# A change to a kernel

A Trainium2 kernel in raw Bass. Each change is traced through the code before it is run; then its result is given, and at the end why.

## The inputs

From the reference program:

~~~python
kernel_name = 'mk_metaformer_d2_conv_nchw2048_r4_70dbf0'
~~~

The reference program's inputs, by name, type and shape:

~~~text
x: float32 [4, 512, 16, 16]
L0_conv_w1: float32 [64, 512]
L0_conv_b1: float32 [64]
L0_conv_w2: float32 [64, 512]
L0_conv_b2: float32 [64]
L0_conv_w3: float32 [512, 512]
L0_conv_b3: float32 [512]
L0_conv_alpha: float32 [1]
L0_ffn_ln_weight: float32 [512]
L0_ffn_router_weight: float32 [512, 16]
L0_ffn_gate_up_proj: float32 [16, 512, 2048]
L0_ffn_down_proj: float32 [16, 1024, 512]
L0_ffn_shared_gate_w: float32 [512, 1024]
L0_ffn_shared_up_w: float32 [512, 1024]
L0_ffn_shared_down_w: float32 [1024, 512]
L1_conv_W: float32 [512, 512, 9, 1]
L1_conv_b: float32 [512]
L1_ffn_w1: float32 [1408, 512]
L1_ffn_w2: float32 [1408, 512]
L1_ffn_w3: float32 [512, 1408]
~~~

## The kernel

This version passes the check below. Parts that the changes do not touch are left out, as marked.

~~~python
from contextlib import ExitStack
import numpy as np
import concourse.bass as bass
from concourse import mybir
from concourse.alu_op_type import AluOpType as ALU
FP32 = mybir.dt.float32
BF16 = mybir.dt.bfloat16
U32 = mybir.dt.uint32
F16 = mybir.dt.float16
F8 = mybir.dt.float8e4
ACT = mybir.ActivationFunctionType
AX = mybir.AxisListType
P = 128
BATCH, C, IMH, IMW = 4, 512, 16, 16
SP = IMH * IMW
TOK = BATCH * SP
NT = TOK // P
KC = C // P
D = 64
EXPERTS, TOPK = 16, 4
FF = 1024
# ... lines 22 to 36 left out
FH = FF // P
PIECE = 2048
PIECES = 6
RING = 3
# ... lines 41 to 65 left out
def attention_and_routing(nc, io, keep):
    ctx = ExitStack()
    with ctx:
# ... lines 69 to 78 left out
        xn_cm = sb("xn_cm", [P, KC, TOK])
        w12 = sb("w12", [P, KC, 2 * D])
        w3 = sb("w3", [P, KC, C])
        b12 = sb("b12", [D, 2])
        b3 = sb("b3", [P, C])
        part = sb("part", [P, C])
# ... lines 85 to 90 left out
        e12 = sb("e12", [D, 2, 2, SP])
        nmax = sb("nmax", [P, NT])
        prob = sb("prob", [P, 2, SP])
        psum_row = sb("psum_row", [P, NT])
        gain = sb("gain", [P, NT])
        prob_t = sb("prob_t", [P, 2, SP])
# ... lines 97 to 114 left out
        before = sb("before", [P, NT, EXPERTS])
# ... lines 116 to 138 left out
        pe_ = bank("pe_")
# ... lines 140 to 186 left out
        def _(sp):
            for n in range(BATCH):
                sp.dma_start(x_cm[:, :, n * SP:(n + 1) * SP],
# ... lines 190 to 192 left out
                sp.dma_start(weights[:, i, :].rearrange("p (k m) -> p k m", m=io[name].shape[1]),
                             io[name].rearrange("(k p) m -> p k m", p=P)).then_inc(last_in[i], 16)
            sp.wait_ge(x_turned, NT)
            for j in range(2):
                for dst, src in gate_up_piece(raw[:, j, :], j, *shared_sources(io)[0:2]):
                    sp.dma_start(dst, src).then_inc(first_in, 16)
            sp.wait_ge(first_in, 4 * 16)
        @block.gpsimd
        def _(pool):
            pool.memset(ident[:, :], 0.0).then_inc(pool_step, 1)
            pool.memset(ones[:, :], 1.0).then_inc(pool_step, 1)
            pool.wait_ge(pool_step, 2)
            pool.affine_select(out=ident[:, :], in_=ident[:, :], compare_op=ALU.not_equal, fill=1.0,
                               base=0, pattern=[[-1, P]], channel_multiplier=1).then_inc(const_ready, 1)
            pool.affine_select(out=upper[:, :], in_=ones[:, :], compare_op=ALU.is_gt, fill=0.0,
                               base=0, pattern=[[1, P]], channel_multiplier=-1).then_inc(const_ready, 1)
            pool.iota(expert_ids[:, :], pattern=[[1, EXPERTS]], base=0, channel_multiplier=0,
                      allow_small_or_imprecise_dtypes=True).then_inc(const_ready, 1)
            pool.iota(base[:, :], pattern=[[CAP, EXPERTS]], base=0, channel_multiplier=0,
                      allow_small_or_imprecise_dtypes=True).then_inc(const_ready, 1)
            pool.iota(token_ids[:, :], pattern=[[P, NT]], base=0, channel_multiplier=1,
                      allow_small_or_imprecise_dtypes=True).then_inc(const_ready, 1)
            pool.iota(places[:, :], pattern=[[1, SLOT_COLS]], base=0, channel_multiplier=0,
                      allow_small_or_imprecise_dtypes=True).then_inc(const_ready, 1)
            pool.wait_ge(abs_added, 1)
            nc.gpsimd.partition_all_reduce(abs_all[:, :], abs_sum[:, :], P, bass.bass_isa.ReduceOp.add).then_inc(abs_summed, 1)
            pool.wait_ge(scale_ready, 1)
            for i in range(2):
                nc.gpsimd.tensor_scalar(weights[:, i, :], weights[:, i, :], w_scale[:, i:i + 1], ROUND,
                                        ALU.mult, ALU.add).then_inc(rounded, 1)
        @block.scalar
        def _(act):
            act.dma_start(w12[:, :, 0:D], io["w1t"].rearrange("(k p) m -> p k m", p=P)).then_inc(w_in, 16)
            act.dma_start(w12[:, :, D:2 * D], io["w2t"].rearrange("(k p) m -> p k m", p=P)).then_inc(w_in, 16)
            act.dma_start(b12[:, 0:1], io["b1"].rearrange("(a b) -> a b", b=1)).then_inc(w_in, 16)
            act.dma_start(b12[:, 1:2], io["b2"].rearrange("(a b) -> a b", b=1)).then_inc(w_in, 16)
            act.dma_start(w3[:, :, :], io["w3t"].rearrange("(k p) m -> p k m", p=P)).then_inc(w_in, 16)
            act.dma_start(b3[:, :], io["b3"].rearrange("(a b) -> a b", a=1).to_broadcast([P, C])).then_inc(w_in, 16)
            act.dma_start(alpha[:, :], io["alpha"].rearrange("(a b) -> a b", a=1).to_broadcast([P, 1])).then_inc(w_in, 16)
            act.dma_start(lnw[:, :], io["lnw"].rearrange("(a b) -> a b", a=1).to_broadcast([P, C])).then_inc(w_in, 16)
            act.dma_start(router[:, :, :], io["router"].rearrange("(k p) m -> p k m", p=P)).then_inc(w_in, 16)
            for t in range(NT):
                act.wait_ge(x_turned, t + 1)
                nc.scalar.copy(x_tm[:, t, :], pa[t % 2][:, :]).then_inc(x_kept, 1)
            def xn_copy(t):
                act.wait_ge(xn_turned, t + 1)
                nc.scalar.copy(xn_cm[:, :, t * P:(t + 1) * P],
                               pb[t % 2][:, :].rearrange("p (k m) -> p k m", k=KC)).then_inc(xn_cm_ready, 1)
            def relu(n):
                act.wait_ge(e_summed, n + 1)
# ... lines 243 to 249 stand in the diff
                if s >= 2:
                    act.wait_ge(prob_turned, s - 1)
                nc.scalar.activation(prob[:, s % 2, :], ps[:, 0:SP], ACT.Exp,
                                     bias=nmax[:, s:s + 1], accum_out=psum_row[:, s:s + 1]).then_inc(prob_ready, 1)
            def sum_abs(j):
                i, part = divmod(j, ABS_PARTS)
                n = KC * W1 // ABS_PARTS
                if part == 0:
                    act.wait_ge(last_in[i], 16)
                if j:
                    act.wait_ge(abs_ready, j)
                nc.scalar.activation(abs_w[:, 0:n], weights[:, i, part * n:(part + 1) * n], ACT.Abs,
                                     accum_out=abs_part[:, i, part:part + 1]).then_inc(abs_ready, 1)
            def make_ternary(i, count):
                act.wait_ge(cut, count)
                nc.scalar.activation(ternary[:, i, :], weights[:, i, :], ACT.Copy, bias=-ROUND, saturate=False)
            def zn_copy(t):
                act.wait_ge(zn_turned, t + 1)
                if t >= 2:
                    act.wait_ge(routed, t - 1)
                nc.scalar.copy(zn_cm[:, t % 2, :, :],
                               zn_bank(t)[:, :].rearrange("p (k m) -> p k m", k=KC)).then_inc(zn_cm_ready, 1)
            for t in FIRST:
                xn_copy(t)
            act.wait_ge(w_in, 9 * 16)
            relu(0)
            exp(0)
            for s in range(NT):
                if s + 1 < NT:
                    if (s + 1) % 2 == 0:
                        relu((s + 1) // 2)
                    exp(s + 1)
                if s < ABS_TILES:
                    for j in range(s * 3 * ABS_PARTS // ABS_TILES, (s + 1) * 3 * ABS_PARTS // ABS_TILES):
                        sum_abs(j)
                if s >= 6:
                    zn_copy(2 * (s - 6))
                act.wait_ge(prob_turned, s + 1)
                if s >= 2:
                    act.wait_ge(mixed, s - 1)
                nc.scalar.copy(prob_t[:, s % 2, :], pt[:, 0:SP]).then_inc(prob_t_ready, 1)
                if s == 0:
                    for t in REST:
                        xn_copy(t)
                if s >= 6:
                    zn_copy(2 * (s - 6) + 1)
            make_ternary(2, 1)
            for t in REST:
                zn_copy(t)
            make_ternary(0, 2)
            act.wait_ge(shifted_ready, 2)
            nc.scalar.activation(elog[:, :, :], elog[:, :, :], ACT.Exp).then_inc(elog_ready, 1)
            nc.scalar.activation(etop[:, :, :], etop[:, :, :], ACT.Exp).then_inc(elog_ready, 1)
            make_ternary(1, 3)
        @block.tensor
        def _(pe):
            pe.wait_ge(const_ready, 2)
            for t in range(NT):
                if t % 2 == 0:
                    pe.wait_ge(x_in[t // 2], 16)
                if t >= 2:
                    pe.wait_ge(x_kept, t - 1)
                for k in range(KC):
                    mm = nc.tensor.transpose(pa[t % 2][:, k * P:(k + 1) * P], x_cm[:, k, t * P:(t + 1) * P],
                                             ident[:, :])
                mm.then_inc(x_turned, 1)
            def turn_xn(t):
                pe.wait_ge(xn_ready, t + 1)
                if t >= 2:
                    pe.wait_ge(xn_cm_ready, t - 1)
                for k in range(KC):
                    mm = nc.tensor.transpose(pb[t % 2][:, k * P:(k + 1) * P], xn_tm[:, t, k * P:(k + 1) * P],
                                             ident[:, :])
                mm.then_inc(xn_turned, 1)
            def reduce(n):
# ... lines 325 to 334 stand in the diff
                pe.wait_ge(e_ready, 2 * n + 2)
                if s >= 1:
                    pe.wait_ge(prob_ready, s)
                nc.tensor.matmul(ps[:, 0:SP], e12[:, n % 2, 0, i * P:(i + 1) * P], e12[:, n % 2, 1, :],
                                 start=True, stop=True).then_inc(scored, 1)
            def assemble(s):
                if s >= 2:
                    pe.wait_ge(w3_added, s - 1)
                else:
                    pe.wait_ge(x_kept, NT)
                for k in range(KC):
                    mm = nc.tensor.matmul(pa[s % 2][:, :], xn_cm[:, k, s * P:(s + 1) * P], w3[:, k, :],
                                          start=(k == 0), stop=(k == KC - 1))
                mm.then_inc(w3_summed, 1)
            def turn_prob(s):
                pe.wait_ge(prob_ready, s + 1)
                if s >= 1:
                    pe.wait_ge(prob_t_ready, s)
                for j in range(2):
                    mm = nc.tensor.transpose(pt[:, j * P:(j + 1) * P], prob[:, s % 2, j * P:(j + 1) * P], ident[:, :])
                mm.then_inc(prob_turned, 1)
            def mix(s):
                pe.wait_ge(prob_t_ready, s + 1)
                if s >= 2:
                    pe.wait_ge(x1_ready, s - 1)
                else:
                    pe.wait_ge(xn_cm_ready, NT)
                for j in range(2):
                    mm = nc.tensor.matmul(pb[s % 2][:, :], prob_t[:, s % 2, j * P:(j + 1) * P],
                                          xn_tm[:, s // 2 * 2 + j, :], start=(j == 0), stop=(j == 1))
                mm.then_inc(mixed, 1)
            def turn_zn(t):
                pe.wait_ge(zn_ready, t + 1)
                if 1 <= t < GROUP:
                    pe.wait_ge(zn_cm_ready, t)
                for k in range(KC):
                    mm = nc.tensor.transpose(zn_bank(t)[:, k * P:(k + 1) * P], zn(t)[:, k * P:(k + 1) * P], ident[:, :])
                mm.then_inc(zn_turned, 1)
            def route(t):
                pe.wait_ge(zn_cm_ready, t + 1)
                if t == 0:
                    pe.wait_ge(e_ready, 2 * BATCH)
                for k in range(KC):
                    mm = nc.tensor.matmul(pe_[:, t * EXPERTS:(t + 1) * EXPERTS], zn_cm[:, t % 2, k, :], router[:, k, :],
                                          start=(k == 0), stop=(k == KC - 1))
                mm.then_inc(routed, 1)
            for t in FIRST:
                turn_xn(t)
            pe.wait_ge(w_in, 9 * 16)
            reduce(0)
# ... lines 385 to 419 left out
        def _(dve):
# ... lines 421 to 443 left out
            def row_max(s):
                dve.wait_ge(scored, s + 1)
                V.tensor_reduce(nmax[:, s:s + 1], ps[:, 0:SP], AX.X, ALU.max,
# ... lines 447 to 512 left out
            link(V.tensor_copy(logits[:, :, :], pe_[:, 0:NT * EXPERTS].rearrange("p (t e) -> p t e", e=EXPERTS)))
# ... lines 514 to 572 left out
def experts(nc, io, keep):
    ctx = ExitStack()
    with ctx:
# ... lines 576 to 585 left out
        w_hi = sb("w_hi", [P, RING, PIECE], F16)
        w_lo = sb("w_lo", [P, RING, PIECE], F16)
# ... lines 588 to 601 left out
        h_hi = sb("h_hi", [P, FH, HALF], F16)
        h_lo = sb("h_lo", [P, FH, HALF], F16)
        y_sb = sb("y_sb", [P, 3, C])
        third = sb("third", [P, KC, THIRD])
        got = sb("got", [P, BACK_RING, C])
        conv, bias = got[:, 0:KC, :], got[0:1, KC, :]
        conv_hi, conv_lo = keep["conv_hi"], keep["conv_lo"]
        bias_hi, bias_lo = keep["bias_hi"], keep["bias_lo"]
        mv, rstd = keep["scan_mv"], keep["scan_rstd"]
        st = sb("st", [P, NT, 6])
        scratch = sb("scratch2", [P, 2 * NT])
        gate_ps = [bank("gate_ps0"), bank("gate_ps1")]
        up_ps = [bank("up_ps0"), bank("up_ps1")]
        y_ps = [bank(f"y_ps{j}") for j in range(4)]
        turn_ps = [gate_ps[0], up_ps[0], gate_ps[1], up_ps[1]]
        third_ps = y_ps[2][:, 0:KC * THIRD].rearrange("p (k n) -> p k n", k=KC)
        raw_in = [sem(f"raw_in{j}") for j in range(RING)]
        hi_ready = sem("hi_ready")
        split_ready = sem("split_ready")
        half_summed = sem("half_summed")
        z_hi_ready = sem("z_hi_ready")
        z_ready = sem("z_ready")
        tokens_out = [sem(f"tokens_out{j}") for j in range(Z_RING)]
        x_in = sem("x_in")
        listed = sem("listed")
        placed = sem("placed")
        list_summed = sem("list_summed")
        ids_ready = sem("ids_ready")
        rows_in = sem("rows_in")
        rows_turned = sem("rows_turned")
        x_hi_ready = sem("x_hi_ready")
        x_lo_ready = sem("x_lo_ready")
        gu_summed = sem("gu_summed")
        silu_ready = sem("silu_ready")
        hid_ready = sem("hid_ready")
        h_hi_ready = sem("h_hi_ready")
        h_ready = sem("h_ready")
        y_summed = sem("y_summed")
        third_summed = sem("third_summed")
        third_ready = sem("third_ready")
        y_taken = sem("y_taken")
        y_out = sem("y_out")
        y_free = sem("y_free")
        got_in = [sem(f"got_in{j}") for j in range(BACK_RING)]
        added = sem("added")
        conv_in = sem("conv_in")
        conv_hi_ready = sem("conv_hi_ready")
        dve_step = sem("dve_step2")
        block = ctx.enter_context(nc.Block())
        ROUTED = tiles_of(CAP)
        SHARED = tiles_of(HALF)
# ... lines 653 to 659 stand in the diff
            return eng.value_load(rounds[0:1, 0:1], min_val=1, max_val=MAX_ROUNDS)
        @block.sync
        def _(sp):
            def load(U, j, sources):
                slot = j % RING
                sp.wait_ge(split_ready, U * (2 * PIECES) + (2 * j + 2))
                for dst, src in sources:
                    sp.dma_start(dst, src).then_inc(raw_in[slot], 16)
            def pieces(U, gate, up, down, first, last):
                for j in range(first, last):
                    if j < 4:
                        load(U, j, gate_up_piece(raw[j % RING], j, gate, up))
                    else:
                        v = down_view(raw[j % RING])
                        k = (j - 4) * DOWN_K
                        load(U, j, [(v[:, 0:2, :], down[:, k:k + 2, :]), (v[:, 2:4, :], down[:, k + 2:k + 4, :])])
            def turn_rows(j, source, w):
                sp.dma_start(x16[:, :, j * P:j * P + w], source, transpose=True).then_inc(x_in, 16)
            shared = shared_sources(io)
            for j in range(2):
                sp.sem_inc(raw_in[j], 32)
            pieces(0, *shared, 2, PIECES)
            sp.dma_start(conv, io["conv_w"].rearrange("(k p) m -> p k m", p=P)).then_inc(conv_in, 16)
            sp.dma_start(bias, io["conv_b"].rearrange("(a b) -> a b", a=1)).then_inc(conv_in, 16)
            n = rounds_of(sp)
            with sp.Fori(0, n) as r:
                with sp.Fori(0, EXPERTS) as e:
                    gu = io["gate_up"][bass.ds(e, 1), :, :].rearrange("o (k p) f -> p (o k) f", p=P)
# ... lines 688 to 708 stand in the diff
                pool.wait_ge(x_in, u * (16 * len(ROUTED)))
                pool.nop(nofuse=True)
                nc.gpsimd.tensor_copy(slot_ids[:, :], lists[:, bass.ds(u * UNIT_COLS, UNIT_COLS)]).then_inc(ids_ready, 1)
                pool.wait_ge(ids_ready, u + 1)
                pool.nop(nofuse=True)
                for j, w in enumerate(ROUTED):
                    pool.indirect_dma_start(
                        out=rows16[0:w, j, :], out_offset=None, in_=io["tokens"],
                        in_offset=bass.IndirectOffsetOnAxis(ap=slot_ids[0:w, j:j + 1], axis=0)).then_inc(rows_in, 16)
            def store(u):
                pool.wait_ge(y_taken, u + 2)
                base = u * CAP
                pool.dma_start(io["slot_y"][bass.ds(base, 2 * P), :].rearrange("(j p) c -> p j c", p=P),
                               y_sb[:, 0:2, :]).then_inc(y_out, 16)
                pool.dma_start(io["slot_y"][bass.ds(base + 2 * P, CAP - 2 * P), :],
                               y_sb[0:CAP - 2 * P, 2, :]).then_inc(y_out, 16)
                pool.wait_ge(y_out, u * 32 + 32)
                pool.sem_inc(y_free, 1)
            def bring_back(source):
                for i in range(NT * TOPK):
                    k, t = divmod(i, NT)
                    if i >= BACK_RING:
                        pool.wait_ge(added, i - BACK_RING + 1)
                    pool.indirect_dma_start(
                        out=got[:, i % BACK_RING, :], out_offset=None, in_=source,
                        in_offset=bass.IndirectOffsetOnAxis(ap=slots[:, t, k:k + 1], axis=0)).then_inc(got_in[i % BACK_RING], 16)
            pool.sem_inc(y_free, 1)
            for t in range(NT):
                pool.wait_ge(z_ready, t + 1)
                pool.dma_start(io["tokens"][t * P:(t + 1) * P, :],
                               z16[:, t % Z_RING, :, :].rearrange("p h c -> p (h c)")).then_inc(tokens_out[t % Z_RING], 16)
            for j in range(Z_RING):
                pool.wait_ge(tokens_out[j], 16 * (NT // Z_RING))
            pool.wait_ge(listed, 1)
            gather(0)
            n = rounds_of(pool)
            with pool.Fori(0, n * EXPERTS) as u:
                gather(u + 1)
                store(u)
            pool.wait_ge(rows_in, n * (EXPERTS * 48) + 48)
            pool.nop(nofuse=True)
            with pool.If(n < 2):
                bring_back(io["slot_y"][0:ROUND_SLOTS, :])
            with pool.Else():
                bring_back(io["slot_y"])
        @block.scalar
        def _(act):
            S = nc.scalar
            def hi(U, j, part):
                act.wait_ge(raw_in[j % RING], (U * (PIECES // RING) + j // RING) * 32 + 32)
                if j == 0:
                    act.wait_ge(gu_summed, U * FH)
                elif j == 1:
                    act.wait_ge(half_summed, U)
                elif j == 2:
                    act.wait_ge(y_summed, U)
                else:
                    act.wait_ge(gu_summed, U * FH + 2 * (j - 2))
                c = slice(part * PIECE // 2, (part + 1) * PIECE // 2)
                S.mul(w_hi[:, j % RING, c], raw[j % RING][:, c], W_SCALE).then_inc(hi_ready, 1)
            def hidden(U, m, n):
                act.wait_ge(gu_summed, U * FH + m + 1)
                S.activation(gated[:, m % 2, 0:n], gate_ps[m % 2][:, 0:n], ACT.Silu, scale=1.0 / W_SCALE).then_inc(silu_ready, 1)
                act.wait_ge(hid_ready, U * FH + m + 1 + 2)
                S.copy(h_hi[:, m, 0:n], hid[:, m % 2, 0:n]).then_inc(h_hi_ready, 1)
            def turn(i, n):
                for k in range(KC):
                    act.wait_ge(rows_turned, i * KC + k + 1)
                    S.copy(x_hi[:, k, 0:n], turn_ps[k][:, 0:n]).then_inc(x_hi_ready, 1)
            def take(u):
                act.wait_ge(y_summed, u + 2)
                act.wait_ge(y_free, u + 1)
                for j in range(2):
                    S.mul(y_sb[:, j, :], y_ps[j][:, :], 1.0 / W_SCALE)
                S.copy(y_sb[0:THIRD, 2, :], y_ps[3][0:THIRD, :]).then_inc(y_taken, 1)
            def take_third(u):
                act.wait_ge(third_summed, u + 1)
                S.mul(third[:, :, :], third_ps, 1.0 / W_SCALE).then_inc(third_ready, 1)
            def z_high(t):
                if t >= Z_RING:
# ... lines 789 to 801 stand in the diff
            unit(0, HALF, lambda m: [z_high(t) for t in SPLIT_BESIDE.get(m, ())])
# ... lines 803 to 815 stand in the diff
            unit(last, HALF)
        @block.vector
        def _(dve):
            V = nc.vector
            done = [0]
            def step(ins):
                done[0] += 1
                ins.then_inc(dve_step, 1)
            def link(ins):
                done[0] += 1
                ins.then_inc(dve_step, 1)
                dve.wait_ge(dve_step, done[0])
            def lo(U, j, part):
                dve.wait_ge(hi_ready, U * (2 * PIECES) + (2 * j + part + 1))
                c = slice(part * PIECE // 2, (part + 1) * PIECE // 2)
                V.scalar_tensor_tensor(w_lo[:, j % RING, c], raw[j % RING][:, c], W_SCALE, w_hi[:, j % RING, c],
                                       ALU.mult, ALU.subtract).then_inc(split_ready, 1)
            def hidden(U, m, n):
                dve.wait_ge(silu_ready, U * FH + m + 1)
                V.scalar_tensor_tensor(hid[:, m % 2, 0:n], up_ps[m % 2][:, 0:n], 1.0 / W_SCALE, gated[:, m % 2, 0:n],
                                       ALU.mult, ALU.mult).then_inc(hid_ready, 1)
                dve.wait_ge(h_hi_ready, U * FH + m + 1)
                V.tensor_tensor(h_lo[:, m, 0:n], hid[:, m % 2, 0:n], h_hi[:, m, 0:n],
                                ALU.subtract).then_inc(h_ready, 1)
            def turn(i, n):
                for k in range(KC):
                    dve.wait_ge(x_hi_ready, i * KC + k + 1)
                    V.tensor_tensor(x_lo[:, k, 0:n], turn_ps[k][:, 0:n], x_hi[:, k, 0:n],
                                    ALU.subtract).then_inc(x_lo_ready, 1)
            def add_shared():
                dve.wait_ge(y_summed, 1)
                for t in range(len(SHARED)):
# ... lines 848 to 858 stand in the diff
                if k:
                    dve.wait_ge(added, i - NT + 1)
                V.scalar_tensor_tensor(x_tm[:, t, :], got[:, i % BACK_RING, :], aff[:, t, k:k + 1], x_tm[:, t, :],
                                       ALU.mult, ALU.add).then_inc(added, 1)
            def beside_last(m):
                for i in range(3 * (m - 1), 3 * m):
                    if i >= 0:
                        add_back(i)
            def find_places():
                flat = slots[:, :, :].rearrange("p t k -> p (t k)")
                step(V.tensor_copy(place16[:, :], places[:, :]))
                link(V.tensor_copy(at[:, 0, :], flat))
                link(V.tensor_scalar(at[:, 1, :], at[:, 0, :], 1.0 / CAP, 0.5 / CAP - 0.5, ALU.mult, ALU.add))
                link(V.tensor_scalar(at[:, 1, :], at[:, 1, :], ROUND, None, ALU.add))
                link(V.tensor_scalar(at[:, 1, :], at[:, 1, :], -ROUND, None, ALU.add))
                link(V.scalar_tensor_tensor(at[:, 0, :], at[:, 1, :], float(UNIT_COLS * P - CAP), at[:, 0, :],
                                            ALU.mult, ALU.add))
                link(V.tensor_copy(at_int[:, 1, :], at[:, 0, :]))
                step(V.tensor_scalar(at_int[:, 0, :], at_int[:, 1, :], P - 1, None, ALU.bitwise_and))
                link(V.tensor_scalar(at_int[:, 1, :], at_int[:, 1, :], P.bit_length() - 1, None, ALU.logical_shift_right))
                link(V.tensor_copy(at[:, :, :], at_int[:, :, :]))
            def mark(first, last):
                for i in range(first, last):
                    V.tensor_scalar(at_row[:, i, :], place16[:, 0:P], at[:, 0, i:i + 1], None, ALU.is_equal)
                    ins = V.tensor_scalar(at_col[:, i, :], place16[:, :], at[:, 1, i:i + 1],
                                          token_ids[:, i // TOPK:i // TOPK + 1], ALU.is_equal, ALU.mult)
                ins.then_inc(placed, 1)
            def beside_first(m):
                if m < MARKS - 1:
                    mark((m + 1) * MARK, (m + 2) * MARK)
                for t in SPLIT_BESIDE.get(m, ()):
                    dve.wait_ge(z_hi_ready, t + 1)
                    V.tensor_tensor(z16[:, t % Z_RING, 1, :], rows[:, t, :], z16[:, t % Z_RING, 0, :],
                                    ALU.subtract).then_inc(z_ready, 1)
                if m == MARKS:
                    dve.wait_ge(list_summed, 1)
# ... lines 895 to 901 stand in the diff
            find_places()
            mark(0, MARK)
            unit(0, HALF, beside_first)
            dve.wait_ge(conv_hi_ready, 2)
            link(V.tensor_tensor(conv, conv, conv_hi[:, :, :], ALU.subtract))
# ... lines 907 to 919 stand in the diff
            for i in range(3 * (FH - 1), NT * TOPK):
                add_back(i)
            dve.wait_ge(added, NT * TOPK)
            for t in range(len(SHARED)):
                step(V.bn_stats(st[:, t, :], x_tm[:, t, :]))
            for j in range(len(SHARED)):
                t = len(SHARED) + j
                dve.wait_ge(y_summed, last + (j + 1))
                link(V.scalar_tensor_tensor(x_tm[:, t, :], y_ps[j][:, :], 1.0 / W_SCALE, x_tm[:, t, :], ALU.mult, ALU.add))
                step(V.bn_stats(st[:, t, :], x_tm[:, t, :]))
            dve.wait_ge(dve_step, done[0])
            for t in range(NT):
                step(V.bn_aggr(mv[:, t, :], st[:, t, :]))
            dve.wait_ge(dve_step, done[0])
            rsqrt(nc, link, rstd[:, :], mv[:, :, 1], 1.0, LN_C_EPS, scratch)
        @block.tensor
        def _(pe):
            T = nc.tensor
            def turn_first():
                for k in range(KC):
                    for j in range(len(SHARED)):
                        mm = T.transpose(turn_ps[k][:, j * P:(j + 1) * P], rows[:, j, k * P:(k + 1) * P], ident[:, :])
                    mm.then_inc(rows_turned, 1)
            def three(out, hi_a, lo_a, hi_b, lo_b, first, last, **flags):
                T.matmul(out, hi_a, hi_b, start=first, stop=False, **flags)
                T.matmul(out, hi_a, lo_b, start=False, stop=False, **flags)
                return T.matmul(out, lo_a, hi_b, start=False, stop=last, **flags)
            def add_third(m, hi_w, lo_w):
                c = slice(2 * P, CAP)
                for o in range(KC):
                    oc = slice(o * P, (o + 1) * P)
                    mm = three(third_ps[:, o, :], hi_w[:, m % DOWN_K, oc], lo_w[:, m % DOWN_K, oc], h_hi[:, m, c], h_lo[:, m, c],
                               m == 0 and o == 0, m == FH - 1, skip_group_check=True)
                return mm
            def sum_lists(part):
                pe.wait_ge(placed, part + 1)
                for i in range(part * MARK, (part + 1) * MARK):
                    mm = T.matmul(y_ps[3][:, 0:SLOT_COLS], at_row[:, i, :], at_col[:, i, :], start=(i == 0),
                                  stop=(i == NT * TOPK - 1))
                if part == MARKS - 1:
                    mm.then_inc(list_summed, 1)
            def unit(U, tiles, beside=None, last_unit=False):
                n = sum(tiles)
                wide = tiles[-1] < P
                for j in range(4):
                    pe.wait_ge(split_ready, U * (2 * PIECES) + 2 * (j + 1 + RING))
                    hi_w, lo_w = gu_view(w_hi[:, j % RING, :]), gu_view(w_lo[:, j % RING, :])
                    for i in range(2):
                        m = 2 * j + i
                        pe.wait_ge(hid_ready, U * FH + m + 1)
                        for g, ps in enumerate((gate_ps[i], up_ps[i])):
                            for k in range(KC):
                                c = slice(i * P, (i + 1) * P)
                                mm = three(ps[:, 0:n], hi_w[:, k, g, c], lo_w[:, k, g, c], x_hi[:, k, 0:n], x_lo[:, k, 0:n],
                                           k == 0, k == KC - 1)
                        mm.then_inc(gu_summed, 1)
                        if beside:
                            beside(m)
                for d in range(2):
                    j = 4 + d
                    pe.wait_ge(split_ready, U * (2 * PIECES) + 2 * (j + 1 + RING))
                    if d == 0 and not (isinstance(U, int) and U == 0):
                        pe.wait_ge(y_taken, U)
                    elif d == 0:
                        pe.wait_ge(listed, 1)
                    hi_w, lo_w = down_view(w_hi[:, j % RING, :]), down_view(w_lo[:, j % RING, :])
# ... lines 986 to 991 stand in the diff
                        else:
                            pe.sem_inc(third_summed, 1)
                    if d == 1 and last_unit:
                        steps = [(k, i) for i in range(len(tiles)) for k in range(DOWN_K)]
                        pe.wait_ge(h_ready, U * FH + FH)
                    for k, i in steps:
                        m, w = d * DOWN_K + k, tiles[i]
                        c = slice(i * P, i * P + w)
                        if i == 0 and not (d == 1 and last_unit):
                            pe.wait_ge(h_ready, U * FH + m + 1)
                        mm = three(y_ps[i][0:w, :], h_hi[:, m, c], h_lo[:, m, c], hi_w[:, k, :], lo_w[:, k, :],
                                   m == 0, m == FH - 1)
                        if wide and d == 0 and i == 1:
                            mm = add_third(m, hi_w, lo_w)
                        if k == DOWN_K - 1 and d == 1 and last_unit:
                            mm.then_inc(y_summed, 1)
                    if d == 0:
                        mm.then_inc(half_summed, 1)
                    elif not last_unit:
                        if wide:
                            pe.wait_ge(third_ready, U)
                            pe.nop(nofuse=True)
                            for o in range(KC):
                                mm = T.transpose(y_ps[3][0:THIRD, o * P:(o + 1) * P], third[:, o, :], ident[:, :])
                        mm.then_inc(y_summed, 1)
            turn_first()
            pe.wait_ge(x_lo_ready, KC)
            unit(0, SHARED, lambda m: sum_lists(m - 1) if 1 <= m <= MARKS else None)
            n = rounds_of(pe)
            with pe.Fori(0, n * EXPERTS) as u:
                pe.wait_ge(x_in, (u + 1) * (16 * len(ROUTED)))
                few = pe.value_load(narrow[0:1, bass.ds(u, 1)], min_val=0, max_val=1)
                with pe.If(few > 0):
                    unit(u + 1, tiles_of(NARROW))
                with pe.Else():
                    unit(u + 1, ROUTED)
            last = n * EXPERTS + 1
            pe.wait_ge(x_in, n * (EXPERTS * 16 * len(ROUTED)) + 16 * len(SHARED))
            unit(last, SHARED, last_unit=True)
SIDE = BATCH * IMW
def scan(nc, io, keep):
    ctx = ExitStack()
    with ctx:
        def sb(name, shape, dt=FP32):
            return ctx.enter_context(nc.sbuf_tensor(name, shape, dt))
        def bank(name):
            return ctx.enter_context(nc.psum_tensor(name, [P, 512], FP32))
        def sem(name):
            return ctx.enter_context(nc.semaphore(name))
        x_tm, ident, state = keep["x_tm"], keep["ident"], keep["state"]
# ... lines 1042 to 1178 left out
def ternary_ffn(nc, io, keep):
    ctx = ExitStack()
    with ctx:
# ... lines 1182 to 1221 left out
        h_ready = sem("h3_ready")
# ... lines 1223 to 1254 left out
        def _(sp):
            for n in range(BATCH):
                sp.wait_ge(out_ready, 2 * n + 2)
                sp.dma_start(io["out"][n].rearrange("(k p) h w -> p k (h w)", p=P),
                             out_cm[:, :, n * SP:(n + 1) * SP]).then_inc(out_sent, 16)
# ... lines 1260 to 1269 left out
        def _(act):
# ... lines 1271 to 1286 left out
            def square(t):
                act.wait_ge(h_ready, 3 * t + 3)
# ... lines 1289 to 1305 left out
            for t in range(NT):
                for i, (c, n) in enumerate(PARTS):
                    g = 3 * t + i
                    act.wait_ge(gu_summed, g + 1)
                    if g >= 2:
                        act.wait_ge(h_ready, g - 1)
# ... lines 1312 to 1338 left out
        def _(pe):
# ... lines 1340 to 1384 left out
            for t in range(NT):
                pe.wait_ge(q_cm_ready, t + 1)
                for i, (c, n) in enumerate(PARTS):
                    g = 3 * t + i
                    if g >= 2:
                        pe.wait_ge(h_ready, g - 1)
# ... lines 1391 to 1416 left out
        def _(dve):
# ... lines 1418 to 1452 left out
            def h_max(t):
                dve.wait_ge(h_ready, 3 * t + 3)
# ... lines 1455 to 1486 left out
            for t in range(NT):
                for i, (c, n) in enumerate(PARTS):
                    g = 3 * t + i
                    dve.wait_ge(silu_ready, g + 1)
                    V.scalar_tensor_tensor(h[:, t % 4, c:c + n], gu_ps[2 * (g % 2) + 1][:, 0:n], col(U_SCALE, t),
                                           silu[:, g % 2, 0:n], ALU.mult, ALU.mult).then_inc(h_ready, 1)
# ... lines 1493 to 1542 left out
def kernel(**inputs):
# ... lines 1544 to 1558 left out
    io = {k: nc.dram_tensor(f"in_{k}", v.shape, FP32, kind="ExternalInput").ap() for k, v in host.items()}
    io["tokens"] = nc.dram_tensor("tokens", (TOK, 2 * C), F16, kind="Internal").ap()
    io["slot_y"] = nc.dram_tensor("slot_y", (SLOTS, C), FP32, kind="Internal").ap()
    io["out"] = nc.dram_tensor("out", a["x"].shape, FP32, kind="ExternalOutput").ap()
# ... lines 1563 to 1565 left out
~~~

## The check

Each version is built for the chip and then run in the instruction-level simulator with its race detector on. The run must end, and the outputs must be finite and agree with the reference within bounds. A version can fail by a data race, a semaphore race, a deadlock, NaN or inf, wrong values, a read of memory that it has not written, or a refusal by the build. The simulator fills memory that was never written with NaN and refuses most reads of bytes that still belong to an earlier tile.

## Change 1, to the kernel above

~~~diff
--- before.py
+++ after.py
@@ -243,7 +243,7 @@
                 if n >= 2:
                     act.wait_ge(scored, 2 * (n - 1))
                 for j in range(2):
-                    nc.scalar.activation(e12[:, n % 2, j, :], pe_[0:D, j * SP:(j + 1) * SP], ACT.Relu,
+                    nc.scalar.activation(e12[:, n % 2, j, :], pe_[j * D:(j + 1) * D, 0:SP], ACT.Relu,
                                          bias=b12[:, j:j + 1]).then_inc(e_ready, 1)
             def exp(s):
                 act.wait_ge(max_ready, s + 1)
@@ -325,10 +325,9 @@
                 pe.wait_ge(xn_cm_ready, 2 * n + 2)
                 if n >= 1:
                     pe.wait_ge(e_ready, 2 * n)
-                for j in range(2):
-                    for k in range(KC):
-                        mm = nc.tensor.matmul(pe_[0:D, j * SP:(j + 1) * SP], w12[:, k, j * D:(j + 1) * D],
-                                              xn_cm[:, k, n * SP:(n + 1) * SP], start=(k == 0), stop=(k == KC - 1))
+                for k in range(KC):
+                    mm = nc.tensor.matmul(pe_[:, 0:SP], w12[:, k, :], xn_cm[:, k, n * SP:(n + 1) * SP],
+                                          start=(k == 0), stop=(k == KC - 1))
                 mm.then_inc(e_summed, 1)
             def score(s):
                 n, i = divmod(s, 2)
@@ -653,7 +652,8 @@
         MARKS = 4
         SPLIT_BESIDE = {3: (0, 1), 4: (2, 3), 5: (4, 5), 6: (6, 7)}
         MARK = NT * TOPK // MARKS
-        FIRST_HALVES = [(j, part) for j in range(2) for part in range(2)]
+        HALVES = [(j, part) for j in range(PIECES) for part in range(2)]
+        AHEAD = 5
         def down_view(piece):
             return piece.rearrange("p (k c) -> p k c", k=DOWN_K)
         def rounds_of(eng):
@@ -688,21 +688,21 @@
                     dn = io["down"][bass.ds(e, 1), :, :].rearrange("o (k p) c -> p (o k) c", p=P)
                     U = r * EXPERTS + e + 1
                     sources = (gu[:, :, 0:FF], gu[:, :, FF:2 * FF], dn)
-                    pieces(U, *sources, 0, RING)
+                    pieces(U, *sources, 0, 2)
                     sp.wait_ge(gu_summed, U * FH)
                     sp.nop(nofuse=True)
                     sp.wait_ge(rows_in, U * (16 * len(ROUTED)))
                     sp.nop(nofuse=True)
                     for j, w in enumerate(ROUTED):
                         turn_rows(j, rows16[0:w, j, :], w)
-                    pieces(U, *sources, RING, PIECES)
+                    pieces(U, *sources, 2, PIECES)
             last = n * EXPERTS + 1
-            pieces(last, *shared, 0, RING)
+            pieces(last, *shared, 0, 2)
             sp.wait_ge(gu_summed, last * FH)
             sp.nop(nofuse=True)
             for j, w in enumerate(SHARED):
                 turn_rows(j, io["tokens"][HALF + j * P:HALF + (j + 1) * P, :], w)
-            pieces(last, *shared, RING, PIECES)
+            pieces(last, *shared, 2, PIECES)
         @block.gpsimd
         def _(pool):
             def gather(u):
@@ -789,13 +789,13 @@
                     act.wait_ge(tokens_out[t % Z_RING], 16 * (t // Z_RING))
                 S.copy(z16[:, t % Z_RING, 0, :], rows[:, t, :]).then_inc(z_hi_ready, 1)
             def unit(U, n, beside=None):
-                for j in range(4):
-                    for part in range(2):
-                        hidden(U, 2 * j + part, n)
-                        hi(U, j + 2, part)
-                        if beside:
-                            beside(2 * j + part)
-            for j, part in FIRST_HALVES:
+                for m in range(FH):
+                    hidden(U, m, n)
+                    if m + AHEAD < len(HALVES):
+                        hi(U, *HALVES[m + AHEAD])
+                    if beside:
+                        beside(m)
+            for j, part in HALVES[0:AHEAD]:
                 if (j, part) == (1, 0):
                     turn(0, HALF)
                 hi(0, j, part)
@@ -803,13 +803,15 @@
             act.wait_ge(conv_in, 32)
             S.copy(conv_hi[:, :, :], conv).then_inc(conv_hi_ready, 1)
             S.copy(bias_hi[:, :], bias).then_inc(conv_hi_ready, 1)
-            for j, part in FIRST_HALVES:
+            for j, part in HALVES[0:AHEAD]:
                 hi(1, j, part)
             n = rounds_of(act)
             with act.Fori(0, n * EXPERTS) as u:
                 unit(u + 1, CAP)
+                for j, part in HALVES[0:2]:
+                    hi(u + 2, j, part)
                 take_third(u)
-                for j, part in FIRST_HALVES:
+                for j, part in HALVES[2:AHEAD]:
                     hi(u + 2, j, part)
                 take(u)
             last = n * EXPERTS + 1
@@ -848,11 +850,11 @@
                     last = V.scalar_tensor_tensor(x_tm[:, t, :], y_ps[t][:, :], 1.0 / W_SCALE, x_tm[:, t, :], ALU.mult, ALU.add)
                 last.then_inc(y_taken, 1)
             def unit(U, n, beside):
-                for j in range(4):
-                    for part in range(2):
-                        hidden(U, 2 * j + part, n)
-                        beside(2 * j + part)
-                        lo(U, j + 2, part)
+                for m in range(FH):
+                    hidden(U, m, n)
+                    beside(m)
+                    if m + AHEAD < len(HALVES):
+                        lo(U, *HALVES[m + AHEAD])
             def add_back(i):
                 k, t = divmod(i, NT)
                 dve.wait_ge(got_in[i % BACK_RING], 16 * (i // BACK_RING + 1))
@@ -895,7 +897,7 @@
                     V.tensor_copy(lists[:, :], y_ps[3][:, 0:SLOT_COLS]).then_inc(listed, 1)
             dve.sem_inc(split_ready, 2 * RING)
             dve.sem_inc(hid_ready, 2)
-            for j, part in FIRST_HALVES:
+            for j, part in HALVES[0:AHEAD]:
                 if (j, part) == (1, 0):
                     turn(0, HALF)
                 lo(0, j, part)
@@ -907,13 +909,13 @@
             link(V.tensor_tensor(bias, bias, bias_hi[:, :], ALU.subtract))
             V.tensor_scalar(conv_lo[:, :, :], conv, LOW_SCALE, None, ALU.mult)
             V.tensor_scalar(bias_lo[:, :], bias, LOW_SCALE, None, ALU.mult)
-            for j, part in FIRST_HALVES:
+            for j, part in HALVES[0:AHEAD]:
                 lo(1, j, part)
             add_shared()
             n = rounds_of(dve)
             with dve.Fori(0, n * EXPERTS) as u:
                 unit(u + 1, CAP, lambda m: None)
-                for j, part in FIRST_HALVES:
+                for j, part in HALVES[0:AHEAD]:
                     lo(u + 2, j, part)
             last = n * EXPERTS + 1
             unit(last, HALF, beside_last)
@@ -986,6 +988,7 @@
                     steps = [(k, i) for k in range(DOWN_K) for i in range(len(tiles)) if tiles[i] == P]
                     if d == 1 and not last_unit and not (isinstance(U, int) and U == 0):
                         if wide:
+                            pe.wait_ge(h_ready, U * FH + FH)
                             for m in range(DOWN_K, FH):
                                 mm = add_third(m, hi_w, lo_w)
                             mm.then_inc(third_summed, 1)
~~~

### Trace

1. Hunks.
- `relu`: the read becomes `pe_[j * D:(j + 1) * D, 0:SP]`; `e12`, `b12` unchanged.
- `reduce`: one group of KC matmuls, lhsT `w12[:, k, :]` (128 x 128), output `pe_[:, 0:SP]`.
- `FIRST_HALVES` gives way to `HALVES` (12 pairs) and `AHEAD = 5`.
- sp: `turn_rows` follows 2 pieces, not 3, in the loop and the last unit; `raw_in`, `x_in`, `split_ready`.
- act `unit`: after `hidden(m)` comes `hi` of `HALVES[m+5]`; prologues do 5 halves; in the loop two halves precede `take_third`.
- dve `unit` and prologues: the same shift for `lo`.
- pe: `wait_ge(h_ready, U * FH + FH)` before the d == 1 `add_third`.

2. `reduce`. M = 128, N = 256 fp32, 1 KiB, inside one bank; one group, `start` at k = 0. Partitions 0-63 hold the w1 result and 64-127 the w2 result. `w12` is written before `pe.wait_ge(w_in, 9 * 16)`. Reuse is guarded by `e_ready >= 2n`, and `route(0)` by `e_ready >= 2 * BATCH`. Closed.

3. `relu`, j = 1. Input is PSUM partitions 64-127; output `e12` and bias `b12[:, 1:2]` start at partition 0, 64 channels each. Is the shifted start legal? The Trainium skill's page "SBUF — State Buffer" describes an operand as having its own start address, with one channel count per instruction; the start-partition comparison in "VectorE: DVE Perf Modes" concerns SBUF inputs of Vector instructions. 64 is a quadrant boundary. For ACTIVATE with differing input and output starts the Trainium skill does not say. Channel i reads partition 64+i with b2[i], the intended value. Those bytes are written by `reduce` before `e_summed >= n + 1`. Legality stays a residual risk.

4. Counts per unit. `hi`: 5 in prologue plus m = 0..6 (m + 5 < 12) gives 12, in `HALVES` order. `lo` likewise. `hi_ready` target `12U + 2j + part + 1` and `split_ready` (preset 6) keep their meaning. For `last`, the loop's trip u = 16n-1 does `hi(u+2 = last)` halves 0..4, and `unit(last)` does the other 7. Unit 0 and unit 1 prologues give 5 each. Totals agree.

5. New half (2,0) in the act prologue. `hi(U,2,0)` waits `raw_in[2] >= 64U + 32` and `y_summed >= U`. Slot 2 was last read by piece 5 of U-1. `y_summed` is 1 after unit 0 and U after unit U-1, so the overwrite of `w_hi` slot 2 is ordered. Can `y_summed` arrive?
- U = 0: trivial; piece 2 loads at `split_ready >= 6`, the preset.
- U = 1: PE unit 0, d == 1, needs `split_ready >= 18` (all 12 `lo(0)`, the last inside dve `unit(0)`), `listed` (m = 4) and `h_ready` 8. None lies behind the act prologue.
- U = u+2: PE needs `third_ready >= u+1`; `take_third(u)` now stands before halves 2..4. Met.
Load (U,2) waits `split_ready >= 12U + 6`, all `lo` of U-1, but now sits after `turn_rows` on sp.

6. sp order. For unit U: loads 0, 1 need `12U + 2`, `12U + 4`, that is `lo(U-1,3,1)` and `lo(U-1,4,1)`, at dve m = 2 and m = 4. Then `gu_summed >= 8U`, reached in PE unit U-1's gate/up phase. Then `rows_in >= 48U` from `gather(U-1)`. The head of `gather` is left out; the printed wait is `x_in >= 48(U-1)`. Pool issues `gather(u+1)` after `store(u-1)`, which needs `y_taken >= u+1` from `take(u-1)`. For U = 2: `gather(1)` runs at trip 0 needing only `x_in >= 48`. For U = 3: `gather(2)` follows `store(0)`, which follows `take(0)`, which follows `hi(2,2,0)`, which needs load (2,2), issued after `turn_rows` of unit 2 and so before unit 3's waits. The chain points backward by one unit each time: no cycle. For `last` there is no `rows_in` wait.

7. `take(u)` now stands behind `hi(u+2,2,0)`. It needs `y_summed >= u+2` (already its own wait) and load (u+2,2), resolved in step 6. `y_free >= u+1` comes from `store(u-1)`. PE unit u+2 needs `y_taken >= u+2` only at d == 0. dve's `lo(u+2,2,0)` waits on that `hi`; nothing PE needs to finish unit u+1 comes later on dve. `add_shared` follows `lo(1,2,0)`, whose `hi` needs load (1,2), after `rows_in >= 48` from `gather(0)`, which needs `listed` and `tokens_out`, all produced in unit 0.

8. Halves inside the unit, against `gu_summed`. m=0: (2,1), `y_summed >= U`. m=1: (3,0) waits `8U+2`; `hidden(1)` has just waited `8U+2`. m=2: (3,1). m=3: (4,0) waits `8U+4`, equal to `hidden(3)`. m=4: (4,1). m=5: (5,0) waits `8U+6`, equal to `hidden(5)`. m=6: (5,1). Each slot overwrite follows PE's last read: piece 0 ends at m=1, piece 1 at m=3, piece 2 at m=5.
PE needs piece 2 complete before m=4 (done at m=0), piece 3 before m=6 (m=2). Loads: piece 3 needs `12U+8` = `lo(U,0,1)`, piece 4 `lo(U,1,1)`, piece 5 `12U+12` = `lo(U,2,1)` at dve m=0. On sp they follow load 2. All precede their `hi`.

9. `w_lo` writes follow the matching `hi` through `hi_ready`, which itself followed the PE counter, so they are ordered transitively. `raw` reloads wait for both `lo` halves, each after its `hi`. `raw_in[slot]` has one piece in flight, since the next load waits for the split of the former.

10. `hi(u+2,0,*)` before `take_third(u)`: waits load (u+2,0) and `gu_summed >= 8(u+2)`, met by `hidden(u+1,7)`. Load (u+2,0) follows load (u+1,5) on sp and needs `lo(u+1,3,1)`; neither depends on `third_ready`. `hi(u+2,1,*)` waits `half_summed >= u+2`, raised at d == 0 of unit u+1, before the third.

11. `add_third` at d == 1 reads `h_hi`, `h_lo` for m = 4..7. Formerly `split_ready >= 12U+18` implied dve `hidden(7)`, as `lo(5,1)` followed it. Now `lo(5,1)` follows m = 6, so m = 7 would be uncovered; the added `pe.wait_ge(h_ready, U * FH + FH)` closes it, and `h_ready` follows `h_hi_ready`. dve `hidden(7)` needs only `silu_ready` and `h_hi_ready`, reachable. The other d == 1 matmuls wait `h_ready >= 8U + m + 1` at i == 0, or the full count in the last unit. In the narrow branch `third_summed` is raised without that wait; `take_third(u)` still follows act `hidden(7)`, unchanged by this diff; narrow tile shapes are left out.

12. `x16` (x_hi/x_lo) overwrite by `turn_rows` is still behind `gu_summed >= 8U`; the `rows16` read behind `rows_in`. Moving load 2 later drops only a `split_ready >= 12U+6` wait ahead of the transposes; `x16` readers are the gate/up matmuls and, before unit 0, dve's `turn`, which PE waits for by `x_lo_ready` before its first gate/up matmul, so that wait was not needed. dve `hid` and `gated` reuse: act `hidden(m)` follows `gu_summed m+1`, which followed `hid_ready >= 8U+m+1` (preset 2). `hid[m%2]` is rewritten after `h_lo` of m-2 on dve with waits on `silu_ready`, lines untouched. In the last unit `beside_last` needs `bring_back`, after `store` and `take` of the final trip, which precede act's `unit(last)`.

13. Weighing. No cycle was found and counts agree. The riskiest new ordering, `add_third` reading `h_lo[:, 7]`, is closed by the added `h_ready` wait. The riskiest new operand is `pe_[64:128, 0:SP]` into partitions 0-63, written under `e_summed`; a build refusal there is possible but not shown. The forecast is a pass.

Verdict before the run: it passes the check (chance of passing: 80 in 100).

### Result

The version passed the check. It also gave the right result on a Trainium2 chip.

## Why change 1 passed

A near version failed with a data race:

~~~text
RaceCondition: Single-core race (core 0)
READ(h_hi) without proper synchronization with prior op WRITE(h_hi) which is Activation instruction #144, but this READ is only synchronized with Activation instructions through #142.
Prior Instruction I-1763 : ACT TensorCopy wait:S[hid_ready]>=R[Activation_tmp_1760] out=[dt.float16@h_hi_set+3584:[[4096, 128], [1, 320]]] in=[dt.float32@hid_set+512:[[1024, 128], [1, 320]]]  update:S[h_hi_ready]++1
[cut]
~~~

From that version to this one:

~~~diff
--- before.py
+++ after.py
@@ -244,5 +244,5 @@
                     act.wait_ge(scored, 2 * (n - 1))
                 for j in range(2):
-                    nc.scalar.activation(e12[:, n % 2, j, :], pe_[0:D, j * SP:(j + 1) * SP], ACT.Relu,
+                    nc.scalar.activation(e12[:, n % 2, j, :], pe_[j * D:(j + 1) * D, 0:SP], ACT.Relu,
                                          bias=b12[:, j:j + 1]).then_inc(e_ready, 1)
             def exp(s):
@@ -326,8 +326,7 @@
                 if n >= 1:
                     pe.wait_ge(e_ready, 2 * n)
-                for j in range(2):
-                    for k in range(KC):
-                        mm = nc.tensor.matmul(pe_[0:D, j * SP:(j + 1) * SP], w12[:, k, j * D:(j + 1) * D],
-                                              xn_cm[:, k, n * SP:(n + 1) * SP], start=(k == 0), stop=(k == KC - 1))
+                for k in range(KC):
+                    mm = nc.tensor.matmul(pe_[:, 0:SP], w12[:, k, :], xn_cm[:, k, n * SP:(n + 1) * SP],
+                                          start=(k == 0), stop=(k == KC - 1))
                 mm.then_inc(e_summed, 1)
             def score(s):
@@ -990,4 +989,5 @@
                     if d == 1 and not last_unit and not (isinstance(U, int) and U == 0):
                         if wide:
+                            pe.wait_ge(h_ready, U * FH + FH)
                             for m in range(DOWN_K, FH):
                                 mm = add_third(m, hi_w, lo_w)
~~~

The weak spot is `add_third` at d == 1, which reads `h_hi[:, m, c]` and `h_lo[:, m, c]` for m in `range(DOWN_K, FH)` ahead of the per-m `h_ready` waits of the `steps` loop. The deciding rule comes from the code. In the kernel before the change `lo(U, 5, 1)` followed dve `hidden(U, 7, n)`, so `split_ready >= U * 12 + 18` also covered m = 7. With `AHEAD = 5` that half is done at m = 6, because `m + AHEAD < len(HALVES)` ends there, and the cover is gone.

The added `pe.wait_ge(h_ready, U * FH + FH)` restores it. The eighth `h_ready` increment follows `dve.wait_ge(h_hi_ready, U * FH + m + 1)`, which follows `S.copy(h_hi[:, m, 0:n], ...)`.

The near version lacks this wait; its other differing lines touch `pe_`, not `h_hi`. Its message names WRITE(h_hi), I-1763, at `h_hi_set+3584` in rows of 4096: 7 × 512, so m = 7, 320 wide. The reader is synchronized through Activation #142, the write is #144; the act order is `S.copy` (m = 6), `hi(U, 5, 1)`, Silu (m = 7), `S.copy` (m = 7), so #142 fits `hi(U, 5, 1)`. The reader's line is cut, but every other printed read of `h_hi` stands behind an `h_ready` or `h_hi_ready` wait for its m, which leaves the `three` matmuls of `add_third` at d == 1. The Trainium skill's "Trainium Architecture — The Big Picture" says engines synchronize only through semaphores, so that race would be real on a chip (not run).

The trace in hindsight. Step 11 decided it: `lo(5,1)` now follows m = 6, and the added `h_ready` wait covers m = 7. Steps 4 and 8 recount correctly. One remark in step 6 is false: the head of `gather` is not left out, since `def gather(u):` ends a hunk of the diff and its body is printed from `pool.wait_ge(x_in, u * (16 * len(ROUTED)))` on; the step's conclusion stands. The chip run settles step 3's doubt about legality for this operand: an ACTIVATE reading `pe_` partitions 64-127 into `e12` partitions 0-63 builds and runs. The run also settles the absence of a cycle traced in steps 6 and 7. Step 11's narrow branch rested on left-out tile shapes; step 12 took `x16` to hold `x_hi` and `x_lo` without a printed declaration.

To carry over. When a split such as `lo` moves earlier in its engine's loop, list what each waiter on its counter (`split_ready`) got for free from the old position, here the last `hidden`, and check that each such read now has a wait of its own.
